# Moving the adjacency-to-mask conversion from the GpSimd queue to the Vector queue

A Trainium2 kernel in raw Bass, reviewed for correctness before it was run.

## The reference

~~~python
import numpy as np
import jax
import jax.numpy as jnp
def _softmax(x, axis=-1):
    return jax.nn.softmax(x, axis=axis)
def _gelu(x):
    return jax.nn.gelu(x, approximate=True)
def _silu(x):
    return jax.nn.silu(x)
def _sigmoid(x):
    return jax.nn.sigmoid(x)
def _layernorm(x, axis=-1, eps=1e-5):
    m = jnp.mean(x, axis=axis, keepdims=True)
    v = jnp.var(x, axis=axis, keepdims=True)
    return (x - m) / jnp.sqrt(v + eps)
def _scatter_add(tgt, idx, src, axis=0):
    return tgt.at[idx].add(src)
def _segment_sum(src, seg, n):
    return jax.ops.segment_sum(src, seg, n)
kernel_name = 'mk_adj_resnorm_d1_adj_512_8ec49c'
def setup_inputs(seed: int = 0):
    np.random.seed(seed)
    _w = jnp.asarray
    def _rec_inputs():
        import jax
        import jax.numpy as jnp
        _gk = jax.random.key(seed)
        x = -0.0002928 + 1 * jax.random.normal(jax.random.fold_in(_gk, 1), (8, 2048, 512), jnp.float32)
        _a = jax.random.bernoulli(jax.random.fold_in(_gk, 2), 0.00390625, (8, 2048, 2048))
        adj = _a.astype(jnp.int32)
        return x, adj
    x, adj = _rec_inputs()
    def _L0_gnn_setup():
        import jax, jax.numpy as jnp
        import numpy as np
        ALPHA = 0.2
        def _leaky(x):
            return jnp.where(x >= 0, x, ALPHA * x)
        key = jax.random.key(seed)
        k1, k2, k3, k4 = jax.random.split(key, 4)
        B, N, F_in, F_out = (4, 2048, 512, 512)
        h = jax.random.normal(k1, (B, N, F_in), dtype=jnp.float32)
        W = jax.random.normal(k2, (F_in, F_out), dtype=jnp.float32) * 0.05
        a = jax.random.normal(k3, (2 * F_out, 1), dtype=jnp.float32) * 0.05
        adj = jax.random.randint(k4, (B, N, N), 0, 2, dtype=jnp.int32)
        return {'h': h, 'W': W, 'a': a, 'adj': adj}
    _L0_gnn_all = _L0_gnn_setup()
    _L0_gnn_in = {k: v for k, v in _L0_gnn_all.items() if k in ('W', 'a', )}
    del _L0_gnn_all
    return {
        "x": x,
        "adj": adj,
        "L0_gnn_W": _L0_gnn_in["W"],
        "L0_gnn_a": _L0_gnn_in["a"],
    }
def reference(x, adj, L0_gnn_W, L0_gnn_a):
    import jax
    import jax.numpy as jnp
    def _L0_gnn_ref(h, W, a, adj):
        import jax, jax.numpy as jnp
        import numpy as np
        ALPHA = 0.2
        def _leaky(x):
            return jnp.where(x >= 0, x, ALPHA * x)
        F_out = W.shape[1]
        Wh = jnp.matmul(h, W)
        Wh_sg = jax.lax.stop_gradient(Wh)
        a1 = a[:F_out, 0]
        a2 = a[F_out:, 0]
        s_i = Wh_sg @ a1
        s_j = Wh_sg @ a2
        e = _leaky(s_i[:, :, None] + s_j[:, None, :])
        e = jnp.where(adj > 0, e, jnp.float32(-9000000000000000.0))
        attention = jax.nn.softmax(e, axis=1)
        h_prime = jnp.einsum('bij,bjf->bif', attention, Wh)
        return _leaky(h_prime)
    x = _layernorm(x + _L0_gnn_ref(x, L0_gnn_W, L0_gnn_a, adj), axis=-1)
    return x
_drawn_inputs = setup_inputs
def setup_inputs(seed=0):
    import zlib
    import numpy as np
    out = dict(_drawn_inputs(seed))
    spreads = {}
    factors = {}
    for name, (base, spread) in spreads.items():
        noise = np.random.default_rng([zlib.crc32(name.encode()), seed]).standard_normal(out[name].shape)
        drawn = base * np.exp(spread * noise) if base else spread * noise
        out[name] = jnp.asarray(drawn.astype(out[name].dtype))
    for name, factor in factors.items():
        out[name] = (out[name] * factor).astype(out[name].dtype)
    return out
~~~

## The kernel before

This version passed the check below.

~~~python
import concourse.bass as bass
from concourse import mybir
from contextlib import ExitStack
def graph_attention_resnorm(nc, x, adj, w, a, out):
    f32, f16, bf16, i32 = mybir.dt.float32, mybir.dt.float16, mybir.dt.bfloat16, mybir.dt.int32
    ALU, ACT, AX = mybir.AluOpType, mybir.ActivationFunctionType, mybir.AxisListType
    P = 128
    B, N, D = x.shape
    KT = D // P
    STEPS = N // P
    GT = 4
    GROUPS = STEPS // GT
    IT = STEPS // GT
    PAIR = 2
    CHUNKS = 4
    CR = STEPS // CHUNKS
    CS = CHUNKS // PAIR
    XS = 2
    RING = 4
    ALPHA = 0.2
    EPS = 1e-5
    RISE = 1 / ALPHA - 1
    MASKED = -float(2 ** 53)
    SHIFT = 10.0
    TOP = float(2 ** 14)
    TINY = 1e-30
    CAST, TURN, RECT, SCORE, SPLIT = 8, 6, 6, 5, 4
    x_rows = x.rearrange("b (t p) d -> b t p d", p=P)
    out_rows = out.rearrange("b (t p) d -> b p t d", p=P)
    adj_rows = adj.rearrange("b (t p) j -> b p t j", p=P)
    w_rows = w.rearrange("(t p) f -> p t f", p=P)
    a_rows = a.rearrange("(s f) o -> s (f o)", s=2)
    ctx = ExitStack()
    with ctx:
        def sb(name, shape, dt=f32):
            return ctx.enter_context(nc.sbuf_tensor(name, shape, dt))
        def pb(name, shape, dt=f32):
            return ctx.enter_context(nc.psum_tensor(name, shape, dt))
        def sem(name):
            return ctx.enter_context(nc.semaphore(name))
        adj_sb = sb("adj_sb", [P, RING, CR, PAIR * P], i32)
        mask = sb("mask", [P, 2, STEPS, PAIR * P], bf16)
        score = sb("score", [P, 2, N])
        prob_hi = sb("prob_hi", [P, 2 * GT, N], f16)
        prob_lo = sb("prob_lo", [P, 2 * GT, N], f16)
        val_hi = sb("val_hi", [P, 2 * GT, D], f16)
        val_lo = sb("val_lo", [P, 2 * GT, D], f16)
        acc = sb("acc", [P, STEPS, D])
        x_sb = sb("x_sb", [P, 2, D])
        xstat = sb("xstat", [P, 2, D])
        xres = sb("xres", [P, 2, D])
        hrect = sb("hrect", [P, 2, D])
        xt_hi = sb("xt_hi", [P, 2, KT * P], f16)
        xt_lo = sb("xt_lo", [P, 2, KT * P], f16)
        w_hi = sb("w_hi", [P, KT, D], f16)
        w_lo = sb("w_lo", [P, KT, D], f16)
        wa = sb("wa", [P, 2, D])
        si = sb("si", [P, N])
        si_next = sb("si_next", [P, N])
        diag = sb("diag", [P, GT, P])
        ident = sb("ident", [P, P])
        ident_b = sb("ident_b", [P, P], bf16)
        ones = sb("ones", [P, P])
        junk_d = sb("junk_d", [P, 2, D], bf16)
        junk_a = sb("junk_a", [P, 2, D], bf16)
        s1 = sb("s1", [P, STEPS])
        s2_next = sb("s2_next", [P, STEPS])
        s2 = sb("s2", [P, STEPS])
        l1 = sb("l1", [P, STEPS])
        small = sb("small", [P, 16])
        l1max, xmax, xinv, xscale_next, unscale_next = (small[:, c:c + 1] for c in range(5))
        xscale, unscale_cur, unscale_neg, unscale_pos = (small[:, c:c + 1] for c in range(5, 9))
        wmax, wtop, winv, wscale, wunit = (small[:, c:c + 1] for c in range(9, 14))
        peak = sb("peak", [P, 2])
        negm = sb("negm", [P, 2])
        colsum = sb("colsum", [P, 2])
        inv = sb("inv", [P, 2])
        wacol = sb("wacol", [P, 2 * KT])
        bn = sb("bn", [P, IT, 6])
        mv = sb("mv", [P, IT, 2])
        vareps = sb("vareps", [P, IT])
        rstd = sb("rstd", [P, IT])
        half = sb("half", [P, IT])
        w_sb = acc[:, 0:KT, :]
        w_scaled = acc[:, KT:2 * KT, :]
        a_sb = acc[:, 2 * KT:2 * KT + 2, :]
        turned = pb("turned", [P, N], bf16)
        proj = pb("proj", [P, D])
        aux = pb("aux", [P, D])
        main = [pb(f"main{k}", [P, D]) for k in range(IT)]
        start_in = sem("start_in")
        adj_in = [sem(f"adj_in{k}") for k in range(RING)]
        x_in = [sem(f"x_in{k}") for k in range(2)]
        xstat_in = [sem(f"xstat_in{k}") for k in range(2)]
        xres_in = [sem(f"xres_in{k}") for k in range(2)]
        stored = [sem(f"stored{k}") for k in range(GT)]
        const_made = sem("const_made")
        setup_vec = sem("setup_vec")
        wa_part = sem("wa_part")
        setup_act = sem("setup_act")
        setup_pe = sem("setup_pe")
        cast_done = sem("cast_done")
        turn_done = sem("turn_done")
        score_done = sem("score_done")
        rect_done = sem("rect_done")
        leaky_done = sem("leaky_done")
        negm_done = sem("negm_done")
        exp_done = sem("exp_done")
        phi_done = sem("phi_done")
        plo_done = sem("plo_done")
        inv_done = sem("inv_done")
        xt_done = sem("xt_done")
        xhi_done = sem("xhi_done")
        xlo_done = sem("xlo_done")
        proj_done = sem("proj_done")
        vhi_done = sem("vhi_done")
        vlo_done = sem("vlo_done")
        main_done = sem("main_done")
        freed_act = sem("freed_act")
        freed_vec = sem("freed_vec")
        hrect_done = sem("hrect_done")
        hscaled_done = sem("hscaled_done")
        hleaky_done = sem("hleaky_done")
        resid_done = sem("resid_done")
        bn_part = sem("bn_part")
        bn_done = sem("bn_done")
        rstd_part = sem("rstd_part")
        rstd_done = sem("rstd_done")
        norm_done = sem("norm_done")
        sums_vec = sem("sums_vec")
        sums_act = sem("sums_act")
        diag_done = sem("diag_done")
        spread_done = sem("spread_done")
        spread_read = sem("spread_read")
        scale_part = sem("scale_part")
        scale_done = sem("scale_done")
        switched = sem("switched")
        unscale_done = sem("unscale_done")
        passed = sem("passed")
        block = ctx.enter_context(nc.Block())
        LEAD = {s.name: 1 for s in (hleaky_done, main_done, bn_done, hscaled_done, rstd_part, norm_done, resid_done)}
        LEAD.update({s.name: 16 for s in stored})
        def lead(eng, *sems):
            for s in sems:
                eng.sem_inc(s, LEAD[s.name])
        def wait(eng, s, b, per_batch, count):
            v = b * per_batch + count + (LEAD.get(s.name, 0) if per_batch else 0)
            if not isinstance(v, int) or v > 0:
                eng.wait_ge(s, v)
        def part(eng):
            eng.sem_inc(passed, 1)
        def real(b, l, ahead):
            return not isinstance(b, int) or 0 <= STEPS * b + l + ahead < STEPS * B
        def run(eng, step):
            for l in range(STEPS - CAST - 1, STEPS):
                step(-1, l)
            with eng.Fori(0, B - 1) as b:
                for l in range(STEPS):
                    step(b, l)
            for l in range(STEPS):
                step(B - 1, l)
        def place(b, l):
            return b + l // STEPS, l % STEPS
        @block.sync
        def _(sp):
            lead(sp, *stored)
            sp.dma_start(w_sb, w_rows).then_inc(start_in, 16)
            sp.dma_start(a_sb, a_rows.rearrange("s (o f) -> o s f", o=1).to_broadcast([P, 2, D])).then_inc(start_in, 16)
            def load_stat(b, t):
                wait(sp, sums_vec, b, 2 * STEPS, 2 * (t - 1))
                part(sp)
                wait(sp, sums_act, b, STEPS, t - 1)
                part(sp)
                sp.dma_start(xstat[:, t % 2, :], x_rows[b, t, :, :]).then_inc(xstat_in[t % 2], 16)
            def step(b, l):
                if b != B - 1 if isinstance(b, int) else True:
                    if not isinstance(b, int) and l < STEPS // XS or (isinstance(b, int) and b >= 0 and l < STEPS // XS):
                        for t in range(XS * l, XS * l + XS):
                            load_stat(b + 1, t)
                if real(b, l, CAST + 1):
                    pb_, pt = place(b, l + CAST + 1)
                    for c in range(CS):
                        k = CS * pt + c
                        r, ck = pt // PAIR, CS * (pt % PAIR) + c
                        wait(sp, cast_done, pb_, CS * STEPS, k - RING + 1)
                        part(sp)
                        sp.dma_start(
                            adj_sb[:, k % RING, :, :],
                            adj_rows[pb_, :, CR * ck:CR * ck + CR, r * PAIR * P:(r + 1) * PAIR * P],
                        ).then_inc(adj_in[k % RING], 16)
                if real(b, l, TURN):
                    pb_, pt = place(b, l + TURN)
                    wait(sp, xt_done, pb_, STEPS, pt - 1)
                    part(sp)
                    sp.dma_start(x_sb[:, pt % 2, :], x_rows[pb_, pt, :, :]).then_inc(x_in[pt % 2], 16)
                if isinstance(b, int) and b < 0:
                    return
                if l >= STEPS - GT:
                    t = l - (STEPS - GT)
                    for it in range(IT * t, IT * t + IT):
                        wait(sp, resid_done, b, STEPS, max(it - 1, 0))
                        part(sp)
                        sp.dma_start(xres[:, it % 2, :], x_rows[b, it, :, :]).then_inc(xres_in[it % 2], 16)
                    if t:
                        store(b, t - 1)
                    if t == GT - 1:
                        store(b, t)
            def store(b, t):
                wait(sp, norm_done, b, STEPS, IT * t + IT)
                part(sp)
                sp.dma_start(out_rows[b, :, IT * t:IT * t + IT, :], acc[:, IT * t:IT * t + IT, :]).then_inc(stored[t], 16)
            for t in range(STEPS):
                load_stat(0, t)
            run(sp, step)
            for t in range(GT):
                sp.wait_ge(stored[t], 16 * B + LEAD[stored[t].name])
        @block.gpsimd
        def _(pool):
            lead(pool, hleaky_done, rstd_part, resid_done)
            nc.gpsimd.memset(ident[:, :], 0.0).then_inc(const_made, 1)
            nc.gpsimd.memset(ones[:, :], 1.0).then_inc(const_made, 1)
            nc.gpsimd.memset(half[:, :], -0.5).then_inc(const_made, 1)
            pool.wait_ge(const_made, 3)
            nc.gpsimd.affine_select(out=ident[:, :], in_=ident[:, :], compare_op=ALU.not_equal, fill=1.0,
                                    base=0, pattern=[[-1, P]], channel_multiplier=1).then_inc(const_made, 1)
            pool.wait_ge(const_made, 4)
            nc.gpsimd.tensor_copy(ident_b[:, :], ident[:, :]).then_inc(const_made, 1)
            def step(b, l):
                if real(b, l, CAST):
                    pb_, pt = place(b, l + CAST)
                    r = pt // PAIR
                    wait(pool, turn_done, pb_, STEPS, PAIR * (r - 1))
                    for c in range(CS):
                        k = CS * pt + c
                        ck = CS * (pt % PAIR) + c
                        wait(pool, adj_in[k % RING], pb_, 16 * CS * STEPS // RING, 16 * (k // RING + 1))
                        part(pool)
                        nc.gpsimd.tensor_scalar(mask[:, r % 2, CR * ck:CR * ck + CR, :], adj_sb[:, k % RING, :, :],
                                                0.0, MASKED, ALU.is_le, ALU.mult).then_inc(cast_done, 1)
                if real(b, l, RECT):
                    pb_, pt = place(b, l + RECT)
                    wait(pool, rect_done, pb_, STEPS, pt + 1)
                    nc.gpsimd.tensor_tensor(score[:, pt % 2, :], score[:, pt % 2, :], si[:, :], ALU.add).then_inc(leaky_done, 1)
                if isinstance(b, int) and b < 0:
                    return
                if l >= STEPS - GT:
                    t = l - (STEPS - GT)
                    if t:
                        deviations(b, t - 1)
                    for it in range(IT * t, IT * t + IT):
                        wait(pool, hscaled_done, b, STEPS, it + 1)
                        nc.gpsimd.tensor_tensor(acc[:, it, :], acc[:, it, :], hrect[:, it % 2, :], ALU.add).then_inc(hleaky_done, 1)
                        wait(pool, hleaky_done, b, STEPS, it + 1)
                        wait(pool, xres_in[it % 2], b, 16 * STEPS // 2, 16 * (it // 2 + 1))
                        nc.gpsimd.tensor_tensor(acc[:, it, :], acc[:, it, :], xres[:, it % 2, :], ALU.add).then_inc(resid_done, 1)
                    if t == GT - 1:
                        deviations(b, t)
            def deviations(b, t):
                wait(pool, bn_done, b, GT, t + 1)
                part(pool)
                nc.gpsimd.tensor_scalar(vareps[:, :], mv[:, :, 1], EPS, None, ALU.add).then_inc(rstd_part, 1)
                wait(pool, rstd_part, b, GT, t + 1)
                wait(pool, norm_done, b, STEPS, IT * t)
                nc.gpsimd.tensor_tensor(rstd[:, :], vareps[:, :], half[:, :], ALU.pow).then_inc(rstd_done, 1)
            run(pool, step)
        @block.scalar
        def _(act):
            lead(act, hscaled_done)
            act.wait_ge(setup_vec, 7)
            nc.scalar.activation(w_scaled, w_sb, ACT.Copy, scale=wscale).then_inc(setup_act, 1)
            act.wait_ge(setup_act, 1)
            nc.scalar.activation(w_hi[:, :, :], w_scaled, ACT.Copy).then_inc(setup_act, 1)
            for s in range(2):
                act.wait_ge(setup_pe, 2 + s)
                nc.scalar.activation(wa[:, s, :], aux[:, :], ACT.Copy).then_inc(setup_act, 1)
            def sum_tile(b, t):
                wait(act, xstat_in[t % 2], b, 16 * STEPS // 2, 16 * (t // 2 + 1))
                wait(act, sums_act, b, STEPS, t - 1)
                nc.scalar.activation(junk_a[:, t % 2, :], xstat[:, t % 2, :], ACT.Abs, accum_out=l1[:, t:t + 1]).then_inc(sums_act, 1)
            def diagonals(b, k):
                wait(act, sums_vec, b, 2 * STEPS, 2 * (GT * k + GT))
                for t in range(GT):
                    last = nc.scalar.activation(diag[:, t, :], ident[:, :], ACT.Copy, scale=s1[:, GT * k + t:GT * k + t + 1])
                last.then_inc(diag_done, 1)
            def take_spread(b, k):
                wait(act, spread_done, b, GROUPS + 1, k + 1)
                nc.scalar.activation(si_next[:, GT * P * k:GT * P * (k + 1)], aux[:, :], ACT.Copy).then_inc(spread_read, 1)
            def diagonal_of_max(b):
                wait(act, scale_part, b, 4, 1)
                nc.scalar.activation(diag[:, 0, :], ident[:, :], ACT.Copy, scale=l1max).then_inc(diag_done, 1)
            def rectify(b, l):
                pb_, pt = place(b, l + RECT)
                wait(act, plo_done, pb_, STEPS, pt - 1)
                wait(act, switched, pb_, 1, 1)
                nc.scalar.activation(score[:, pt % 2, :], si[:, :], ACT.Relu, bias=s2[:, pt:pt + 1],
                                     scale=RISE).then_inc(rect_done, 1)
            def exponential(b, l):
                pb_, pt = place(b, l + SCORE)
                q = pt % 2
                wait(act, score_done, pb_, STEPS, pt + 1)
                nc.scalar.activation(negm[:, q:q + 1], peak[:, q:q + 1], ACT.Copy, scale=-1.0, bias=SHIFT).then_inc(negm_done, 1)
                wait(act, negm_done, pb_, STEPS, pt + 1)
                wait(act, inv_done, pb_, STEPS, pt - 1)
                nc.scalar.activation(score[:, q, :], score[:, q, :], ACT.Exp, bias=negm[:, q:q + 1],
                                     accum_out=colsum[:, q:q + 1]).then_inc(exp_done, 1)
            def split_prob(b, l):
                pb_, pt = place(b, l + SPLIT)
                wait(act, exp_done, pb_, STEPS, pt + 1)
                wait(act, main_done, pb_, IT * STEPS, IT * GT * (pt // GT - 1))
                nc.scalar.activation(prob_hi[:, pt % (2 * GT), :], score[:, pt % 2, :], ACT.Copy).then_inc(phi_done, 1)
            def split_value(b, l):
                pb_, pt = place(b, l + SPLIT)
                wait(act, inv_done, pb_, STEPS, pt + 1)
                wait(act, proj_done, pb_, STEPS, pt + 1)
                nc.scalar.activation(val_hi[:, pt % (2 * GT), :], proj[:, :], ACT.Copy,
                                     scale=inv[:, pt % 2:pt % 2 + 1]).then_inc(vhi_done, 1)
            def split_x(b, l):
                pb_, pt = place(b, l + SCORE)
                wait(act, xt_done, pb_, STEPS, pt + 1)
                wait(act, proj_done, pb_, STEPS, pt - 1)
                nc.scalar.activation(xt_hi[:, pt % 2, :], aux[:, :], ACT.Copy, scale=xscale).then_inc(xhi_done, 1)
            def keep_first(b, it):
                wait(act, main_done, b, IT * STEPS, it + 1)
                wait(act, stored[it // IT], b, 16, 0)
                nc.scalar.activation(acc[:, it, :], main[it % IT][:, :], ACT.Copy).then_inc(freed_act, 1)
            def scale_rows(b, it):
                wait(act, freed_vec, b, (GROUPS - 1) * STEPS, IT + (GROUPS - 2) * STEPS + it + 1)
                wait(act, hleaky_done, b, STEPS, max(it - 1, 0))
                if it == 0:
                    wait(act, unscale_done, b, 1, 1)
                nc.scalar.activation(hrect[:, it % 2, :], acc[:, it, :], ACT.Relu, scale=unscale_pos).then_inc(hrect_done, 1)
                wait(act, hrect_done, b, STEPS, it + 1)
                nc.scalar.activation(acc[:, it, :], acc[:, it, :], ACT.Copy, scale=unscale_neg).then_inc(hscaled_done, 1)
            def step(b, l):
                before = isinstance(b, int) and b < 0
                follows = not isinstance(b, int) or 0 <= b < B - 1
                g, t = l // GT, l % GT
                def rows(k):
                    if before:
                        return
                    if g == 0:
                        keep_first(b, IT * t + k)
                    if g == GROUPS - 1:
                        scale_rows(b, IT * t + k)
                if real(b, l, SPLIT):
                    split_prob(b, l)
                rows(0)
                if real(b, l, SPLIT):
                    split_value(b, l)
                if real(b, l, SCORE):
                    exponential(b, l)
                rows(1)
                if follows and l < STEPS // XS:
                    for q in range(XS * l, XS * l + XS):
                        sum_tile(b + 1, q)
                if follows and l % 2 == 0 and 2 <= l <= 2 * GROUPS:
                    take_spread(b + 1, l // 2 - 1)
                if real(b, l, SCORE):
                    split_x(b, l)
                if real(b, l, RECT):
                    rectify(b, l)
                rows(2)
                if follows and l % 2 == 1 and l < 2 * GROUPS:
                    diagonals(b + 1, l // 2)
                if follows and l == 2 * GROUPS:
                    diagonal_of_max(b + 1)
                rows(3)
            for t in range(STEPS):
                sum_tile(0, t)
            for k in range(GROUPS):
                diagonals(0, k)
                take_spread(0, k)
            diagonal_of_max(0)
            run(act, step)
        @block.tensor
        def _(pe):
            def spread(n):
                return nc.tensor.matmul(aux[:, 0:n], ones[:, :], diag[:, 0:n // P, :], start=True, stop=True)
            lead(pe, main_done)
            pe.wait_ge(const_made, 5)
            pe.wait_ge(setup_vec, 2)
            spread(P).then_inc(setup_pe, 1)
            for s in range(2):
                pe.wait_ge(setup_vec, 8 + s)
                if s:
                    pe.wait_ge(setup_act, 2 + s)
                spread(KT * P).then_inc(setup_pe, 1)
            pe.wait_ge(setup_act, 4)
            def spread_sums(b, k):
                wait(pe, diag_done, b, GROUPS + 1, k + 1)
                spread(P if k == GROUPS else GT * P).then_inc(spread_done, 1)
            def turn_mask(b, l):
                pb_, pt = place(b, l + TURN)
                wait(pe, cast_done, pb_, CS * STEPS, CHUNKS * (pt // PAIR + 1))
                wait(pe, score_done, pb_, STEPS, pt)
                c = (pt % PAIR) * P
                for i in range(STEPS):
                    last = nc.tensor.transpose(turned[:, i * P:(i + 1) * P], mask[:, (pt // PAIR) % 2, i, c:c + P], ident_b[:, :])
                last.then_inc(turn_done, 1)
            def turn_x(b, l):
                pb_, pt = place(b, l + SCORE)
                wait(pe, x_in[pt % 2], pb_, 16 * STEPS // 2, 16 * (pt // 2 + 1))
                wait(pe, xlo_done, pb_, STEPS, pt)
                for k in range(KT):
                    last = nc.tensor.transpose(aux[:, k * P:(k + 1) * P], x_sb[:, pt % 2, k * P:(k + 1) * P], ident[:, :])
                last.then_inc(xt_done, 1)
            def project(b, l):
                pb_, pt = place(b, l + SPLIT)
                wait(pe, xlo_done, pb_, STEPS, pt + 1)
                wait(pe, vlo_done, pb_, STEPS, pt)
                terms = [(xt_hi, w_hi), (xt_hi, w_lo), (xt_lo, w_hi)]
                for k in range(KT):
                    for n, (l_, r_) in enumerate(terms):
                        last = nc.tensor.matmul(proj[:, :], l_[:, pt % 2, k * P:(k + 1) * P], r_[:, k, :],
                                                start=(k == 0 and n == 0), stop=(k == KT - 1 and n == 2))
                last.then_inc(proj_done, 1)
            def rows(b, l, k):
                g, t = l // GT, l % GT
                it = IT * t + k
                first = 2 * GT * 0 + GT * (g % 2)
                if g == 0 and t == 0:
                    wait(pe, freed_vec, b, (GROUPS - 1) * STEPS, k + 1)
                elif g == 0 or (g == 1 and t == 0):
                    wait(pe, freed_act, b, STEPS, IT * l + k - IT + 1)
                else:
                    wait(pe, freed_vec, b, (GROUPS - 1) * STEPS, IT + IT * l + k - IT + 1 - STEPS)
                for j in range(GT):
                    if it == 0:
                        wait(pe, plo_done, b, STEPS, GT * g + j + 1)
                        wait(pe, vlo_done, b, STEPS, GT * g + j + 1)
                    ph = prob_hi[:, first + j, it * P:(it + 1) * P]
                    pl = prob_lo[:, first + j, it * P:(it + 1) * P]
                    nc.tensor.matmul(main[k][:, :], ph, val_hi[:, first + j, :], start=(j == 0), stop=False)
                    nc.tensor.matmul(main[k][:, :], ph, val_lo[:, first + j, :], start=False, stop=False)
                    last = nc.tensor.matmul(main[k][:, :], pl, val_hi[:, first + j, :], start=False, stop=(j == GT - 1))
                last.then_inc(main_done, 1)
            def step(b, l):
                before = isinstance(b, int) and b < 0
                follows = not isinstance(b, int) or 0 <= b < B - 1
                if real(b, l, SPLIT):
                    project(b, l)
                if follows and l % 2 == 0 and 2 <= l <= 2 * GROUPS:
                    spread_sums(b + 1, l // 2 - 1)
                if not before:
                    rows(b, l, 0)
                if follows and l == 2 * GROUPS + 1:
                    spread_sums(b + 1, GROUPS)
                if real(b, l, TURN):
                    turn_mask(b, l)
                if not before:
                    rows(b, l, 1)
                if follows and l % 2 == 0 and 2 <= l <= 2 * GROUPS:
                    wait(pe, spread_read, b + 1, GROUPS + 1, l // 2)
                if follows and l == 2 * GROUPS + 1:
                    wait(pe, spread_read, b + 1, GROUPS + 1, GROUPS + 1)
                if real(b, l, SCORE):
                    turn_x(b, l)
                if not before:
                    rows(b, l, 2)
                    rows(b, l, 3)
            for k in range(GROUPS + 1):
                spread_sums(0, k)
                wait(pe, spread_read, 0, GROUPS + 1, k + 1)
            run(pe, step)
        @block.vector
        def _(dve):
            dve.sem_inc(freed_vec, IT)
            lead(dve, bn_done, norm_done)
            dve.wait_ge(start_in, 32)
            nc.vector.tensor_reduce(wmax, w_sb, AX.XY, ALU.max, apply_absolute_value=True).then_inc(setup_vec, 1)
            dve.wait_ge(const_made, 5)
            dve.wait_ge(setup_vec, 1)
            nc.vector.tensor_scalar(diag[:, 0, :], ident[:, :], wmax, None, ALU.mult).then_inc(setup_vec, 1)
            dve.wait_ge(setup_pe, 1)
            nc.vector.reduce_max(wtop, aux[:, 0:P], AX.X).then_inc(setup_vec, 1)
            dve.wait_ge(setup_vec, 3)
            nc.vector.tensor_scalar(wtop, wtop, TINY, None, ALU.max).then_inc(setup_vec, 1)
            dve.wait_ge(setup_vec, 4)
            nc.vector.tensor_scalar(wunit, wtop, 1.0 / TOP ** 2, None, ALU.mult).then_inc(setup_vec, 1)
            nc.vector.reciprocal(winv, wtop).then_inc(setup_vec, 1)
            dve.wait_ge(setup_vec, 6)
            nc.vector.tensor_scalar(wscale, winv, TOP, None, ALU.mult).then_inc(setup_vec, 1)
            for s in range(2):
                for k in range(KT):
                    wait(dve, wa_part, 0, 0, s * KT + k - 1)
                    nc.vector.tensor_tensor_reduce(
                        out=junk_d[:, k % 2, :], in0=w_sb[:, k, :], in1=a_sb[:, s, :], scale=1.0, scalar=0.0,
                        op0=ALU.mult, op1=ALU.add, accum_out=wacol[:, s * KT + k:s * KT + k + 1]).then_inc(wa_part, 1)
            dve.wait_ge(wa_part, 2 * KT)
            for s in range(2):
                if s:
                    dve.wait_ge(setup_pe, 2)
                for k in range(KT):
                    last = nc.vector.tensor_scalar(diag[:, k, :], ident[:, :], wacol[:, s * KT + k:s * KT + k + 1],
                                                   None, ALU.mult)
                last.then_inc(setup_vec, 1)
            dve.wait_ge(setup_act, 2)
            nc.vector.tensor_tensor(w_lo[:, :, :], w_scaled, w_hi[:, :, :], ALU.subtract).then_inc(setup_vec, 1)
            dve.wait_ge(setup_vec, 10)
            dve.wait_ge(setup_act, 4)
            def sum_tile(b, t):
                wait(dve, xstat_in[t % 2], b, 16 * STEPS // 2, 16 * (t // 2 + 1))
                for side, sums in enumerate((s1, s2_next)):
                    wait(dve, sums_vec, b, 2 * STEPS, 2 * t + side - 1 if t else 0)
                    nc.vector.tensor_tensor_reduce(
                        out=junk_d[:, side, :], in0=xstat[:, t % 2, :], in1=wa[:, side, :], scale=1.0, scalar=0.0,
                        op0=ALU.mult, op1=ALU.add, accum_out=sums[:, t:t + 1]).then_inc(sums_vec, 1)
            def largest_sum(b):
                wait(dve, sums_act, b, STEPS, STEPS)
                nc.vector.reduce_max(l1max, l1[:, :], AX.X).then_inc(scale_part, 1)
            def scales(b):
                wait(dve, spread_done, b, GROUPS + 1, GROUPS + 1)
                nc.vector.reduce_max(xmax, aux[:, 0:P], AX.X).then_inc(spread_read, 1)
                wait(dve, spread_read, b, GROUPS + 1, GROUPS + 1)
                nc.vector.tensor_scalar(xmax, xmax, TINY, None, ALU.max).then_inc(scale_part, 1)
                wait(dve, scale_part, b, 4, 2)
                nc.vector.reciprocal(xinv, xmax).then_inc(scale_part, 1)
                nc.vector.tensor_scalar(unscale_next, xmax, wunit, None, ALU.mult).then_inc(scale_part, 1)
                wait(dve, scale_part, b, 4, 4)
                nc.vector.tensor_scalar(xscale_next, xinv, TOP, None, ALU.mult).then_inc(scale_done, 1)
            def take_unscale(b):
                wait(dve, hscaled_done, b, STEPS, 0)
                nc.vector.tensor_scalar(unscale_neg, unscale_cur, ALPHA, None, ALU.mult)
                nc.vector.tensor_scalar(unscale_pos, unscale_cur, 1 - ALPHA, None, ALU.mult).then_inc(unscale_done, 1)
            def switch(b):
                wait(dve, leaky_done, b, STEPS, 0)
                wait(dve, xhi_done, b, STEPS, 0)
                wait(dve, xlo_done, b, STEPS, 0)
                wait(dve, unscale_done, b, 1, 0)
                wait(dve, scale_done, b, 1, 1)
                wait(dve, spread_read, b, GROUPS + 1, GROUPS + 1)
                nc.vector.tensor_copy(si[:, :], si_next[:, :])
                nc.vector.tensor_scalar(s2[:, :], s2_next[:, :], RISE, None, ALU.mult)
                nc.vector.tensor_copy(unscale_cur, unscale_next)
                nc.vector.tensor_copy(xscale, xscale_next).then_inc(switched, 1)
                wait(dve, switched, b, 1, 1)
            def mask_score(b, l):
                pb_, pt = place(b, l + SCORE)
                q = pt % 2
                wait(dve, turn_done, pb_, STEPS, pt + 1)
                wait(dve, leaky_done, pb_, STEPS, pt + 1)
                part(dve)
                nc.vector.tensor_tensor_reduce(
                    out=score[:, q, :], in0=turned[:, :], in1=score[:, q, :], scale=ALPHA, scalar=-3.0e38,
                    op0=ALU.add, op1=ALU.max, accum_out=peak[:, q:q + 1]).then_inc(score_done, 1)
            def low_prob(b, l):
                pb_, pt = place(b, l + SPLIT)
                wait(dve, phi_done, pb_, STEPS, pt + 1)
                nc.vector.tensor_tensor(prob_lo[:, pt % (2 * GT), :], score[:, pt % 2, :], prob_hi[:, pt % (2 * GT), :],
                                        ALU.subtract).then_inc(plo_done, 1)
            def invert(b, l):
                pb_, pt = place(b, l + SPLIT)
                wait(dve, exp_done, pb_, STEPS, pt + 1)
                wait(dve, vlo_done, pb_, STEPS, pt - 1)
                nc.vector.reciprocal(inv[:, pt % 2:pt % 2 + 1], colsum[:, pt % 2:pt % 2 + 1]).then_inc(inv_done, 1)
            def low_value(b, l):
                pb_, pt = place(b, l + SPLIT)
                wait(dve, vhi_done, pb_, STEPS, pt + 1)
                nc.vector.scalar_tensor_tensor(
                    out=val_lo[:, pt % (2 * GT), :], in0=proj[:, :], scalar=inv[:, pt % 2:pt % 2 + 1],
                    in1=val_hi[:, pt % (2 * GT), :], op0=ALU.mult, op1=ALU.subtract).then_inc(vlo_done, 1)
            def low_x(b, l):
                pb_, pt = place(b, l + SCORE)
                wait(dve, xhi_done, pb_, STEPS, pt + 1)
                nc.vector.scalar_tensor_tensor(
                    out=xt_lo[:, pt % 2, :], in0=aux[:, :], scalar=xscale, in1=xt_hi[:, pt % 2, :],
                    op0=ALU.mult, op1=ALU.subtract).then_inc(xlo_done, 1)
            def add_rows(b, l, k):
                g, t = l // GT, l % GT
                it = IT * t + k
                wait(dve, main_done, b, IT * STEPS, IT * l + k + 1)
                if g == 1:
                    wait(dve, freed_act, b, STEPS, it + 1)
                else:
                    wait(dve, freed_vec, b, (GROUPS - 1) * STEPS, IT + (g - 2) * STEPS + it + 1)
                nc.vector.tensor_tensor(acc[:, it, :], main[k][:, :], acc[:, it, :], ALU.add).then_inc(freed_vec, 1)
            def moments(b, t):
                for k in range(IT):
                    wait(dve, resid_done, b, STEPS, IT * t + k + 1)
                    wait(dve, bn_done, b, GT, t)
                    nc.vector.bn_stats(bn[:, k, :], acc[:, IT * t + k, :]).then_inc(bn_part, 1)
                wait(dve, bn_part, b, STEPS, IT * t + IT)
                wait(dve, rstd_part, b, GT, t)
                part(dve)
                for k in range(IT):
                    last = nc.vector.bn_aggr(mv[:, k, :], bn[:, k, :])
                last.then_inc(bn_done, 1)
            def normalise(b, t):
                wait(dve, rstd_done, b, GT, t + 1)
                for k in range(IT):
                    it = IT * t + k
                    nc.vector.tensor_scalar(acc[:, it, :], acc[:, it, :], mv[:, k, 0:1], rstd[:, k:k + 1],
                                            ALU.subtract, ALU.mult).then_inc(norm_done, 1)
            def step(b, l):
                before = isinstance(b, int) and b < 0
                follows = not isinstance(b, int) or 0 <= b < B - 1
                g, t = l // GT, l % GT
                def rows(k):
                    if not before and g > 0:
                        add_rows(b, l, k)
                if real(b, l, SCORE):
                    mask_score(b, l)
                rows(0)
                if real(b, l, SPLIT):
                    invert(b, l)
                    low_prob(b, l)
                    low_value(b, l)
                rows(1)
                if follows and l < STEPS // XS:
                    for q in range(XS * l, XS * l + XS):
                        sum_tile(b + 1, q)
                    if l == STEPS // XS - 1:
                        largest_sum(b + 1)
                if follows and l == 2 * GROUPS + 1:
                    scales(b + 1)
                if real(b, l, SCORE):
                    low_x(b, l)
                if l == STEPS - RECT and not before:
                    take_unscale(b)
                if l == STEPS - RECT and real(b, l, RECT):
                    switch(b + 1)
                rows(2)
                last_group = not before and g == GROUPS - 1
                if last_group and t:
                    moments(b, t - 1)
                rows(3)
                if last_group and t:
                    normalise(b, t - 1)
                if last_group and t == GT - 1:
                    moments(b, t)
                    normalise(b, t)
            for t in range(STEPS):
                sum_tile(0, t)
            largest_sum(0)
            scales(0)
            run(dve, step)
_INS = ["x", "adj", "L0_gnn_W", "L0_gnn_a"]
def kernel(**inputs):
    import numpy as np
    import concourse.bacc as bacc
    from concourse.bass_utils import run_bass_kernel_spmd
    nc = bacc.Bacc("TRN2", target_bir_lowering=False, num_devices=1,
                   dynamic_dma_scratch_size=1024)
    arrays, args = {}, []
    for name in _INS:
        v = np.ascontiguousarray(inputs[name])
        arrays[f"in_{name}"] = v
        args.append(nc.dram_tensor(f"in_{name}", v.shape, mybir.dt.from_np(v.dtype), kind="ExternalInput").ap())
    shape = inputs["x"].shape
    args.append(nc.dram_tensor("out_y", shape, mybir.dt.float32, kind="ExternalOutput").ap())
    graph_attention_resnorm(nc, *args)
    r = run_bass_kernel_spmd(nc, [arrays], core_ids=[0])
    return r.results[0]["out_y"]
~~~

## The change

The int32 adjacency chunks are turned into an additive bf16 mask (0 or -2^53) by one `tensor_scalar` per chunk. This version issues that work on VectorE, which reads int32 SBUF data faster than the Q7 cores, and leaves GpSimd with the score add, the residual adds and the variance step. The two chunks of a step are spread over the Vector step, one after `low_value` and one after the last `rows(3)`. The semaphore protocol with the adjacency loads and the mask transposes keeps its counts.

~~~diff
--- before.py
+++ after.py
@@ -225,19 +225,8 @@
                                     base=0, pattern=[[-1, P]], channel_multiplier=1).then_inc(const_made, 1)
             pool.wait_ge(const_made, 4)
             nc.gpsimd.tensor_copy(ident_b[:, :], ident[:, :]).then_inc(const_made, 1)
             def step(b, l):
-                if real(b, l, CAST):
-                    pb_, pt = place(b, l + CAST)
-                    r = pt // PAIR
-                    wait(pool, turn_done, pb_, STEPS, PAIR * (r - 1))
-                    for c in range(CS):
-                        k = CS * pt + c
-                        ck = CS * (pt % PAIR) + c
-                        wait(pool, adj_in[k % RING], pb_, 16 * CS * STEPS // RING, 16 * (k // RING + 1))
-                        part(pool)
-                        nc.gpsimd.tensor_scalar(mask[:, r % 2, CR * ck:CR * ck + CR, :], adj_sb[:, k % RING, :, :],
-                                                0.0, MASKED, ALU.is_le, ALU.mult).then_inc(cast_done, 1)
                 if real(b, l, RECT):
                     pb_, pt = place(b, l + RECT)
                     wait(pool, rect_done, pb_, STEPS, pt + 1)
                     nc.gpsimd.tensor_tensor(score[:, pt % 2, :], score[:, pt % 2, :], si[:, :], ALU.add).then_inc(leaky_done, 1)
@@ -558,8 +547,16 @@
                 wait(dve, vhi_done, pb_, STEPS, pt + 1)
                 nc.vector.scalar_tensor_tensor(
                     out=val_lo[:, pt % (2 * GT), :], in0=proj[:, :], scalar=inv[:, pt % 2:pt % 2 + 1],
                     in1=val_hi[:, pt % (2 * GT), :], op0=ALU.mult, op1=ALU.subtract).then_inc(vlo_done, 1)
+            def cast_mask(b, l, c):
+                if real(b, l, CAST):
+                    pb_, pt = place(b, l + CAST)
+                    r, k, ck = pt // PAIR, CS * pt + c, CS * (pt % PAIR) + c
+                    wait(dve, turn_done, pb_, STEPS, PAIR * (r - 1))
+                    wait(dve, adj_in[k % RING], pb_, 16 * CS * STEPS // RING, 16 * (k // RING + 1))
+                    nc.vector.tensor_scalar(mask[:, r % 2, CR * ck:CR * ck + CR, :], adj_sb[:, k % RING, :, :],
+                                            0.0, MASKED, ALU.is_le, ALU.mult).then_inc(cast_done, 1)
             def low_x(b, l):
                 pb_, pt = place(b, l + SCORE)
                 wait(dve, xhi_done, pb_, STEPS, pt + 1)
                 nc.vector.scalar_tensor_tensor(
@@ -604,8 +601,9 @@
                 if real(b, l, SPLIT):
                     invert(b, l)
                     low_prob(b, l)
                     low_value(b, l)
+                cast_mask(b, l, 0)
                 rows(1)
                 if follows and l < STEPS // XS:
                     for q in range(XS * l, XS * l + XS):
                         sum_tile(b + 1, q)
@@ -623,8 +621,9 @@
                 last_group = not before and g == GROUPS - 1
                 if last_group and t:
                     moments(b, t - 1)
                 rows(3)
+                cast_mask(b, l, 1)
                 if last_group and t:
                     normalise(b, t - 1)
                 if last_group and t == GT - 1:
                     moments(b, t)
~~~

## The check

The check is the build for the chip, then a run in the instruction-level simulator with its race detector on. The run must end, and the outputs must be finite and agree with the reference within bounds. The ways it can end:

A. it passes
B. a data race: two accesses to the same memory (SBUF, PSUM or DRAM) that nothing orders, a PSUM bank conflict among them
C. a semaphore race: a wait that different increments can meet, or an increment or clear that is not ordered with a wait and can change what the wait sees
D. deadlock or hang: instructions wait on each other for ever, whether the build finds the cycle, the simulator stops, or the run times out
E. NaN or inf turns up in an output or on the way
F. wrong values: finite, but they differ from the reference by more than the check allows
G. a read of memory that was never written or still holds another tile's data, or an access out of bounds
H. the build refuses the kernel: no space, an operand or instruction that the hardware rules do not allow, or a check of the builder such as low-precision accumulation
I. the chip stops the program with an error

## The review, before the run

**Who touches what.** `mask` is written by the Vector cast and read by TensorE in `turn_mask`. `adj_sb` is written by SP DMAs and read by the cast. Only the casting engine changes.

**mask reuse.** The cast of pair r overwrites the buffer of pair r-2, whose last tile is 2r-3. `wait(dve, turn_done, pb_, STEPS, PAIR * (r - 1))` requires exactly the turns through 2r-3. At step l this is l+6 turns (l even) or l+5 (l odd). `mask_score` in the same Vector step has already waited for l+6, so the wait is met on arrival. In the prologue the values are -2 and 0, which `wait` skips, and the first real one is 2 at l=12. At symbolic b the smallest value is 16-2=14 for `b + 1` and 6 for `b`.

**mask read.** `turn_mask` for tile l+6 waits for `CHUNKS * (pt // PAIR + 1)` casts. For even l the last of these is tile l+7, cast at Vector step l-1. For odd l it is tile l+6, cast at step l-2. TensorE never needs a cast from its own step. Two casts per step in c order give 32 per batch, matching `CS * STEPS`.

**adj_sb ring.** The load of chunk k waits for `k - RING + 1` casts, so chunk k-4 has been read. Each `adj_in[k % RING]` therefore has one DMA in flight. It receives 8 loads, or 128, per batch, and the wait uses `16 * CS * STEPS // RING` = 128. No later load can satisfy an earlier wait.

**Deadlock.** This is the main risk, because Vector now blocks on SP while SP blocks on Vector.
- The cast at step l needs the load from SP step l-1, which waits for Vector's cast at step l-2.
- That load follows all of SP step l-2, including `store(b, t - 1)`, which needs `normalise` in Vector step l-2.
- At l=15, `moments(b, 3)` needs `xres` loads from SP step 15. The adj loads before them need only casts of Vector step 14.
- `cast_mask(b, l, 1)` sits before `normalise` but waits only on SP step l-1 and PE step l-1.
- Every edge points to an earlier step or earlier code in the same step.
- Prologue: SP loads chunks 0 to 3 at l=7 and 8, Vector casts from l=8, and TensorE first turns at l=10.
- Epilogue: `real` stops casts at l=8 and loads at l=7 of the last batch, so counts agree.

**Ordering lost on GpSimd.** Its remaining work does not lean on the removed waits. The score add follows `rect_done`, which follows `plo_done`. The acc adds use `hscaled_done`, `hleaky_done` and `xres_in`. `vareps` is protected because `bn_done` for t follows `normalise(t-1)`, which waited for `rstd_done`. `si` is rewritten only after `leaky_done`.

**The dropped `part`.** `passed` is never waited on, so it orders nothing. Other Vector instructions follow two waits directly: `add_rows`, `invert`, and `sum_tile`, whose first wait is on a DMA semaphore. `take_unscale` is a `tensor_scalar` behind a register-valued wait. This deserves the least trust, since the reason for `part` elsewhere is not visible in the code.

**Operands and numerics.** Both APs are [128, 4, 256] in SBUF, starting at partition 0. The Trainium skill's VectorE page says integers are converted to fp32 and are exact below 2^24; adjacency is 0 or 1. -2^53 is exact in bf16, and the other result is a signed zero. All tensor inputs of the kernel's Vector instructions start at partition 0, so the skill's two-input quadrant hang cannot apply. No PSUM bank is touched, and the SBUF layout is unchanged.

**Uninitialised data.** All four chunks of a pair are written before its first transpose.

Chances: A 83, B 4, C 3, D 4, E 1, F 2, G 1, H 2, I 0.
Forecast: A

## The result

The version passed the check.

## Which parts matter

Each of these was run through the same check:

- the change without its part at lines 229 to 239 (from `if real(b, l, CAST):`) of the kernel before: failed with a data race ("RaceCondition: Single-core race (core 0) / READ(adj_sb) without proper synchronization with prior op WRITE(adj_sb) that updates adj_in0 to 32, but this READ only waited on adj_in0 >= 16. The prior op is SDMA packets on HWDGE queue of SP (qSPDynamicHW) engines 0,1,2,3,4,5,6,7,8,9,10,11,12,13,14,15 (#22 on engine 0). / Prior Instruction I-144 :  SP DMACopy out=[dt.int32@adj_sb_set:[[4096, 128], [256, 4], [1, 256]]] in=[dt.int32@in_adj_set+256:[[2048, 128], [262144, 4], [1, 256]]] queue=qSPDynamicHW mode=Copy oob_is_err=True cce_op=AluOpType.bypass single_p")
- the change without its part at lines 608 to 608 (from `rows(1)`) of the kernel before: deadlocked ("DeadlockException: Deadlock detected! / simulate(): machine quiescent with 48 timeline(s) still parked — deadlock: /   core 0 I-1050: parked on SemWait { wait: SyncWait { sync_type: semaphore, id: 123, ant_name: Some("rect_done"), wait_mode: sem_ge_imm, wait_value: Some(2), wait_reg: None }, receive_overhead_ns: 35 }")

## Why

The change holds because `cast_done` still receives one increment per chunk, from a single engine, and every cast waits only on work placed earlier. Both ablations break the count: one adds a second increment per chunk, the other leaves half of the chunks without one.

**One caster per chunk.** SP reloads a ring slot behind `wait(sp, cast_done, pb_, CS * STEPS, k - RING + 1)`. This count protects `adj_sb` only while one increment means one chunk fully read. The run that kept the GpSimd block beside the new Vector casts shows it.
- Chunk 4 goes into slot 0 and waits for `cast_done >= 1`. With two casters, either engine's cast of chunk 0 meets that.
- The other engine may still be reading chunk 0. Its read waited only for `adj_in0 >= 16`.
- The tool reports a write that "updates adj_in0 to 32". Its source offset of 256 matches chunk 4, whose `r` is 1.
- The printed message does not show which engine's read was reported.

In the full change the GpSimd block is gone, so the count is sound again.

**Both casts per step.** Pair 0 holds chunks 0 to 3, and `turn_mask` for tile 0 waits for `CHUNKS * (pt // PAIR + 1)`, which is 4. With the call for c=0 left out, Vector casts one chunk per step: chunk 1 at prologue step l=8, chunk 3 at l=9, chunk 5 at l=10.
- The count is then 3. The fourth cast lies in Vector step l=11, after that step's `mask_score`.
- `mask_score` at l=11 is tile 0 and waits for `turn_done >= 1`.
- TensorE reaches tile 0's turn in its step l=10 and waits there for 4 casts. Vector and TensorE therefore wait on each other.
- ScalarE's step l=11 runs `exponential` for tile 0 before `rectify` for tile 1, so it stays at `score_done`.
- GpSimd is the only engine that waits on `rect_done`. At l=11 it needs 2, which is the parked instruction printed in the tool message.

With both calls, four casts are done by the end of Vector step l=9. Tile 0's turn can then run before Vector reaches tile 0's `mask_score`.

**Blocking Vector on SP.** A cast in step l needs the load from SP step l-1. That load needs a cast from step l-2. `wait(dve, turn_done, pb_, STEPS, PAIR * (r - 1))` asks at most l+6 turns, which `mask_score` in the same step already required. The passing run agrees that no cycle is left.

**The mask buffer.** The same `turn_done` wait, which `mask_score` has already met in that step, keeps a cast off the half that TensorE is still transposing. The pass agrees. No run with this wait removed is shown (not run).

**Not settled.** These were not run:
- leaving out the c=1 call alone;
- other positions of the two calls inside the step;
- a split of the casts over both engines.

The Vector version dropped the `part` that stood between the `adj_in` wait and the `tensor_scalar`. The pass shows that this check does not need it there; it does not show why other places have it. Nothing shown says whether the version is faster.

## On a chip

The pass leaves open whether the move gains time on a chip, since no timing is shown. It also leaves the order of real DMA arrivals to the semaphores: the Trainium skill's DMA page says data has landed only at the full increment of 16, which each `adj_in` wait asks for.

## The review in hindsight

The forecast was right. The deciding steps were the count "Two casts per step in c order give 32 per batch" and the trace that "TensorE never needs a cast from its own step". The two ablations failed at just these supports: a second caster made the count reach its threshold early, and a left-out cast call kept it one short of 4 until a cast behind `mask_score`.

The ring paragraph reached the right conclusion, but it said "so chunk k-4 has been read" without stating the condition: all increments of `cast_done` come from one in-order engine, once per chunk. The code supplies this, since the diff removes the GpSimd block whole. Naming it would have shown which slip is dangerous.

The place given the least trust, the dropped `part`, did no harm in this check. The main risk was named as deadlock and worked through with step numbers.

## What to carry to other kernels

When work moves to another engine, check that the old engine's copy is gone. A count that frees a ring slot must match what its wait assumes about each increment; here one increment had to stand for one finished use, and two engines doing the same job could let the slot be rewritten under the slower reader. Then count the increments available before each wait on the engine that now produces them: a producer placed behind a wait that cannot be met without that producer's own increment will deadlock.
